# Decoder layer with 16-head cross-attention followed by a mixture of experts

A Trainium2 kernel in raw Bass, and a series of changes to it. Each change is traced through the code, then its result is given.

The kernel writes one instruction stream per engine and orders the streams with semaphores; an all-engine barrier clears the per-batch ones between the four batches. In `attend`, `NG` = 4 head groups run over `KT` = 13 key tiles: the tensor engine writes score tiles into PSUM banks 4 to 6, the Scalar engine exponentiates them into the eight slots of `probs`, and `weigh` accumulates the weighted values in `OUT_BANK`, which `take_outputs` copies to `oT_sb` once per group. Between these tiles the same loop prepares the next batch: its keys and queries are split into bfloat16 parts, stored to `k_dram` and `q_dram`, and loaded back group by group. Meanwhile the Vector engine reduces the next head group's row maxima from chunks in banks 0 and 1. `project` normalises the heads, applies the output weights and a layer norm, and stores the rows to `x2_dram`. `mixture` then routes all rows through the experts.

## The inputs

The reference program's inputs, by name, type and shape:

~~~text
x: float32 [4, 512, 256]
ctx_1024: float32 [4, 1601, 256]
mask_Bx1xSxS2_if1: int32 [4, 1, 512, 1601]
L0_attn_W_qkv: float32 [256, 768]
L0_attn_b_qkv: float32 [768]
L0_attn_ln_w: float32 [256]
L0_attn_ln_b: float32 [256]
L0_xattn_Wq: float32 [256, 256]
L0_xattn_Wk: float32 [256, 256]
L0_xattn_Wv: float32 [256, 256]
L0_xattn_Wo: float32 [256, 256]
L0_xattn_bo: float32 [256]
L0_ffn_router_w: float32 [64, 256]
L0_ffn_correction_bias: float32 [64]
L0_ffn_up_w: float32 [64, 256, 128]
L0_ffn_down_w: float32 [64, 128, 256]
L0_ffn_shared_up_w: float32 [256, 512]
L0_ffn_shared_down_w: float32 [512, 256]
~~~

## The kernel

This version passes the check below. Parts that the changes do not touch are left out, as marked.

~~~python
import concourse.bass as bass
from concourse import mybir
from contextlib import ExitStack
F32, BF16, I32 = mybir.dt.float32, mybir.dt.bfloat16, mybir.dt.int32
F32R = mybir.dt.float32r
ALU, ACT, AX = mybir.AluOpType, mybir.ActivationFunctionType, mybir.AxisListType
P = 128
B, T, D = 4, 512, 256
S2 = 1601
H, HD = 16, 16
SPAN = 64
E, I_MOE, I_SHARED = 64, 128, 512
EXPERTS = E + I_SHARED // I_MOE
G, TOPK_GROUP, K_TOP = 8, 4, 8
ROUTE_SCALE = 2.5
EPS = 1e-5
MASKED = -1e20
LOWEST = -1e30
DC = D // P
TT = T // P
NT = B * TT
KT = -(-S2 // P)
KW = [min(P, S2 - P * k) for k in range(KT)]
CHUNKS = [(c, min(512, S2 - c)) for c in range(0, S2, 512)]
GH = 4
NG = H // GH
TERMS = [(0, 0), (0, 1), (0, 2), (1, 0), (1, 1), (2, 0)]
ROWS = len(TERMS) * HD
MROWS = 3
K_ROWS = [(0, 3, 0), (3, 2, 0), (5, 1, 0)]
Q_ROWS = [(0, 3, 0), (3, 2, 1), (5, 1, 2)]
PASSES = [(a, w, c) for a, w in ((0, 0), (0, 1), (1, 0)) for c in range(DC)]
MAX_CHUNKS = [(c, min(401, S2 - c)) for c in range(0, S2, 401)]
GROUP_CHUNKS = len(MAX_CHUNKS) * TT * GH
WEIGH_LAG = 2
PRING = 8
SRING = 3
OUT_BANK = 7
PROJ = [(False, 0, c, w) for c, w in CHUNKS] + [(True, m, 0, T) for m in range(DC)] + [(False, 1, c, w) for c, w in CHUNKS]
PIECES = len(PROJ)
STEPS = ([("qk", m) for m in range(2 * DC)] + [("v", 0), ("v", 1), ("band", 0), ("band", 1), ("o", 0), ("o", 1)]
         + [("piece", i, *PROJ[i]) for i in range(4)] + [("x1T", 0), ("x1T", 1)]
         + [("piece", i, *PROJ[i]) for i in range(4, PIECES)]
         + [("vx", i) for i in range(-(-KT // 2))] + [("any", 0)])
PIECE_STEPS = [n for n, step in enumerate(STEPS) if step[0] == "piece"]
STEP_BANKS = [2, 3]
FIRST_BANKS = [2, 3, 4, 5, 6, 7]
EARLY = PIECE_STEPS[-1] + 1
STEPS_AT = {}
for _n in range(len(STEPS)):
    STEPS_AT.setdefault(1 + _n * 8 // 5 if _n < EARLY else 36 + 2 * (_n - EARLY), []).append(_n)
NORM_PARTS = 7
NORMS_AT = 1 + 9 * 8 // 5 + 2
MAX_SPAN = [(0, 11), (2, 11), (2, 11), (3, 13)]
def semaphores(ctx, nc, names):
    return {n: ctx.enter_context(nc.semaphore(n)) for n in names.split()}
def as_range(sems):
    numbers = sorted(s.num for s in sems)
    assert numbers == list(range(numbers[0], numbers[0] + len(numbers)))
    return range(numbers[0], numbers[-1] + 1)
def decoder_layer(nc, x, xT, ctxT, mask, w_qkv, b_qkv, ln_w, ln_b, wqT, wkT, wvT, woT, bo,
                  router_wT, correction, up_w, down_w, out):
    k_dram = nc.dram_tensor("k_dram", (B, ROWS, H, S2), BF16).ap()
    q_dram = nc.dram_tensor("q_dram", (B, ROWS, H, T), BF16).ap()
    x2_dram = nc.dram_tensor("x2_dram", (B * T, D), F32).ap()
    with ExitStack() as ctx:
        ident = ctx.enter_context(nc.sbuf_tensor("ident", [P, P], F32))
        ident_bf = ctx.enter_context(nc.sbuf_tensor("ident_bf", [P, P], BF16))
        ps = ctx.enter_context(nc.psum_tensor("ps", [P, 8, 512], F32))
        attention(nc, ident, ident_bf, ps, k_dram, q_dram, x2_dram, x, xT, ctxT, mask,
                  w_qkv, b_qkv, ln_w, ln_b, wqT, wkT, wvT, woT, bo)
        mixture(nc, x2_dram, ident, ps, router_wT, correction, up_w, down_w, out)
def attention(nc, ident, ident_bf, ps, k_dram, q_dram, x2_dram, x, xT, ctxT, mask,
              w_qkv, b_qkv, ln_w, ln_b, wqT, wkT, wvT, woT, bo):
    with ExitStack() as ctx:
        def sb(name, shape, dt=F32):
            return ctx.enter_context(nc.sbuf_tensor(name, shape, dt))
# ... lines 78 to 128 left out
        with nc.Block(no_gpsimd_drain=True) as block:
            @block.sync
            def _(sp):
                for dst, src in ((w_qkv_sb, w_qkv), (wq_sb, wqT), (wk_sb, wkT), (wv_sb, wvT), (wo_sb, woT)):
                    sp.dma_start(dst[:], src.rearrange("(c p) n -> p c n", p=P)).then_inc(s_weights, 16)
                with nc.allow_non_contiguous_dma(reason="512 bias values, once"):
                    sp.dma_start(qk_bias[:], b_qkv[0:2 * D].rearrange("(c p) -> p c", p=P)).then_inc(s_weights, 16)
                for dst, src in ((v_bias, b_qkv[2 * D:3 * D]), (lnw_sb, ln_w), (lnb_sb, ln_b), (bo_sb, bo)):
                    sp.dma_start(dst[:], src.rearrange("(a n) -> a n", a=1).to_broadcast([P, D])).then_inc(s_weights, 16)
                sp.wait_ge(s_weights, 16 * 10)
            @block.gpsimd
            def _(pool):
                nc.gpsimd.memset(ident[:], 0.0).then_inc(s_ident0, 1)
                nc.gpsimd.memset(band[:], 1.0 / (D * SPAN) ** 0.5).then_inc(s_ident0, 1)
                nc.gpsimd.memset(power[:], -0.5).then_inc(s_ident0, 1)
                pool.wait_ge(s_ident0, 2)
                nc.gpsimd.affine_select(out=ident[:], in_=ident[:], compare_op=ALU.not_equal, fill=1.0,
                                        base=0, pattern=[[-1, P]], channel_multiplier=1).then_inc(s_ident, 1)
                nc.gpsimd.affine_select(out=band[:], in_=band[:], compare_op=ALU.is_ge, fill=0.0,
                                        base=0, pattern=[[1, 2 * P]], channel_multiplier=-1).then_inc(s_const, 1)
                pool.wait_ge(s_const, 1)
                nc.gpsimd.affine_select(out=band[:], in_=band[:], compare_op=ALU.is_ge, fill=0.0,
                                        base=SPAN - 1, pattern=[[-1, 2 * P]], channel_multiplier=1).then_inc(s_const, 1)
                pool.wait_ge(s_const, 2)
            @block.vector
            def _(dve):
                nc.vector.memset(v_aug[:], 1.0).then_inc(s_ones, 1)
                nc.vector.memset(k_aug[ROWS:ROWS + MROWS, :, :, :], 1.0).then_inc(s_ones, 1)
                dve.wait_ge(s_ident, 1)
                nc.vector.tensor_copy(ident_bf[:], ident[:]).then_inc(s_ones, 1)
                nc.vector.memset(ones_bf[:], 1.0).then_inc(s_ones, 1)
                nc.vector.memset(ps[:, OUT_BANK, :], 0.0).then_inc(s_ones, 1)
                dve.wait_ge(s_ones, 5)
        per_batch = semaphores(
# ... lines 163 to 167 left out
        S = per_batch
        s_store = [S["s_store0"], S["s_store1"], S["s_store2"]]
        s_kl = [S["s_kl0"], S["s_kl1"]]
        class Link:
            def __init__(self, dve):
                self.dve, self.n = dve, 0
            def __call__(self, ins):
                self.n += 1
                ins.then_inc(S["s_dve"], 1)
                self.dve.wait_ge(S["s_dve"], self.n)
        def norm_stats(link, dve, src):
            for t in range(TT):
                nc.vector.bn_stats(stats[:, t, :], src[:, t, :]).then_inc(S["s_dve"], 1)
                link.n += 1
            dve.wait_ge(S["s_dve"], link.n)
# ... lines 183 to 185 left out
            dve.wait_ge(S["s_dve"], link.n)
            nc.vector.tensor_scalar(ve[:], mv[:, :, 1], EPS, None, ALU.add).then_inc(S["s_var"], 1)
        def norm_apply(link, dve, count, src, dst):
            dve.wait_ge(S["s_rstd"], count)
            for t in range(TT):
# ... lines 191 to 194 left out
        def rsqrt(pool, n):
            pool.wait_ge(S["s_var"], n + 1)
            nc.gpsimd.tensor_tensor(rstd[:], ve[:], power[:], ALU.pow).then_inc(S["s_rstd"], 1)
        def bcast_rows(ap, n):
            return ap.rearrange("p (a d) -> p a d", a=1).to_broadcast([P, n, ap.shape[1]])
        def taken(n):
# ... lines 201 to 266 left out
        def act_step(act, n, banks):
# ... lines 268 to 285 left out
            else:
                nc.scalar.copy(v_next[0:KW[2 * i], 2 * i, :], ps[0:KW[2 * i], bk, 0:D]).then_inc(S["s_vx_sb"], 1)
        def act_second(act, n):
            i, w = STEPS[n][1], STEPS[n][5]
            act.wait_ge(S["s_rest"], i + 1)
            nc.scalar.copy(parts[:, 1, i % SRING, 0:w], rest[:, i % 2, 0:w]).then_inc(S["s_second"], 1)
        def pool_third(pool, i):
            w = STEPS[PIECE_STEPS[i]][5]
            pool.wait_ge(S["s_second"], i + 1)
            nc.gpsimd.tensor_tensor(parts[:, 2, i % SRING, 0:w], rest[:, i % 2, 0:w],
                                    parts[:, 1, i % SRING, 0:w], ALU.subtract).then_inc(S["s_third"], 1)
        def pool_mask(pool, t):
            pool.wait_ge(S["s_mask"], 16 * (t + 1))
            nc.gpsimd.tensor_scalar(bias_next[:, t, :], mask_sb[:], 0.0, MASKED,
                                    ALU.is_equal, ALU.mult).then_inc(S["s_bias"], 1)
        def dve_step(dve, link, n, banks):
# ... lines 302 to 321 left out
            elif kind == "any":
                dve.wait_ge(S["s_step"], n + 1)
                link(nc.vector.tensor_reduce(lowest_sum[:], ps[0:1, bk, 0:MAX_CHUNKS[0][1]], AX.X, ALU.min))
                nc.vector.tensor_scalar(any_masked[:], lowest_sum[:], 0.0, None, ALU.is_lt).then_inc(S["s_flag"], 1)
        def dve_norms(dve, link, part):
            if part == 0:
# ... lines 328 to 337 left out
            elif part == 5:
                norm_stats(link, dve, u_sb)
            else:
                norm_apply(link, dve, 2, u_sb, x1_next)
                nc.vector.engine_nop().then_inc(S["s_x1"], 1)
        def load_rows(sp, row, mask_row):
            sp.dma_start(xT_sb[:], xT[:, row].rearrange("(c p) t -> p c t", p=P)).then_inc(S["s_x"], 16)
            sp.dma_start(x_sb[:], x[row, :].rearrange("(t p) d -> p t d", p=P)).then_inc(S["s_x"], 16)
            load_mask(sp, mask_row, 0)
        def load_ctx(sp, row):
            sp.dma_start(ctx_sb[:], ctxT[row, :].rearrange("(c p) n -> p c n", p=P)).then_inc(S["s_ctx"], 16)
        def load_mask(sp, mask_row, t):
            if t:
                sp.wait_ge(S["s_bias"], t)
            sp.dma_start(mask_sb[:], mask[mask_row(t), :]).then_inc(S["s_mask"], 16)
        def store_piece(sp, i, batch):
            is_q, m, c0, w = STEPS[PIECE_STEPS[i]][2:]
            sp.wait_ge(S["s_third"], i + 1)
            for row, count, part in (Q_ROWS if is_q else K_ROWS):
                dst = (q_dram if is_q else k_dram)[batch].rearrange("a (i p) h n -> (a i) (p h) n", p=HD)
                src = parts[:, part:part + count, i % SRING, 0:w] if not is_q else \
                    parts[:, part:part + 1, i % SRING, 0:w].to_broadcast([P, count, w])
                sp.dma_start(dst[row:row + count, m * P:(m + 1) * P, c0:c0 + w].rearrange("i r n -> r i n"),
                             src).then_inc(s_store[i % SRING], 16)
        def stores_done(sp):
            for s in range(SRING):
                sp.wait_ge(s_store[s], 16 * 3 * len(range(s, PIECES, SRING)))
        def load_group(sp, g, slot, batch):
            for dst, src in ((k_aug, k_dram), (q_aug, q_dram)):
                sp.dma_start(dst[0:ROWS, slot, :, :], src[batch, :, g * GH:(g + 1) * GH, :].rearrange("a r h n -> (a r) h n")).then_inc(s_kl[slot], 16)
        def pe_max(pe, n, slot):
            part, j, t = n % 4, n // 4 % GH, n // 16 % TT
            if n >= 2:
                pe.wait_ge(S["s_max_taken"], n - 1)
            if n % GROUP_CHUNKS == 0 and n:
                pe.wait_ge(S["s_mr"], n // GROUP_CHUNKS)
            c0, w = MAX_CHUNKS[part]
            nc.tensor.matmul(ps[:, n % 2, 0:w], q_aug[0:ROWS, slot, j, t * P:(t + 1) * P],
                             k_aug[0:ROWS, slot, j, c0:c0 + w], start=True, stop=True).then_inc(S["s_max"], 1)
        def dve_max(dve, n, terms):
            part, j, t = n % 4, n // 4 % GH, n // 16 % TT
            c0, w = MAX_CHUNKS[part]
            dve.wait_ge(S["s_max"], n + 1)
            nc.vector.tensor_tensor_reduce(
                out=ps[:, n % 2, 0:w], in0=ps[:, n % 2, 0:w], in1=terms[:, t, c0:c0 + w], scale=1.0, scalar=LOWEST,
                op0=ALU.add, op1=ALU.max, accum_out=mx[:, part, t * GH + j:t * GH + j + 1]).then_inc(S["s_max_taken"], 1)
        def dve_max_parts(dve, link, count):
            dve.wait_ge(S["s_max_taken"], count * GROUP_CHUNKS)
            if count > 1:
                dve.wait_ge(S["s_mT"], count - 1)
            link(nc.vector.tensor_tensor(m_two[:], mx[:, 0:2, :], mx[:, 2:4, :], ALU.max))
            link(nc.vector.tensor_tensor(m_full[:], m_two[:, 0, :], m_two[:, 1, :], ALU.max))
            link(nc.vector.tensor_scalar(m_parts[:, :, 0], m_full[:], -1.0, None, ALU.mult))
            link(nc.vector.scalar_tensor_tensor(out=m_rest[:], in0=m_full[:], scalar=-1.0, in1=m_parts[:, :, 0],
                                                op0=ALU.mult, op1=ALU.subtract))
            link(nc.vector.tensor_copy(m_parts[:, :, 1], m_rest[:]))
            nc.vector.tensor_tensor(m_parts[:, :, 2], m_rest[:], m_parts[:, :, 1], ALU.subtract).then_inc(S["s_mp"], 1)
            dve.wait_ge(S["s_mp"], count)
        max_rows = ps[ROWS:ROWS + MROWS, 0:2, :].rearrange("p a b -> p (a b)").bitcast(BF16)
        def pe_max_rows(pe, count):
            pe.wait_ge(S["s_mp"], count)
            for j in range(GH):
                for t in range(TT):
                    c0 = j * T + t * P
                    last = nc.tensor.transpose(max_rows[:, c0:c0 + P], m_parts[:, t * GH + j, :], ident_bf[:])
            last.then_inc(S["s_mT"], 1)
        def act_max_rows(act, count, slot):
            act.wait_ge(S["s_mT"], count)
            nc.scalar.copy(q_aug[ROWS:ROWS + MROWS, slot, :, :].rearrange("p a b -> p (a b)"), max_rows).then_inc(S["s_mr"], 1)
        def attend(batch, row, mask_row, ctx_row, next_batch, following):
            groups_max = NG if following else NG - 1
            def chunk_range(g, k):
                first, last = MAX_SPAN[g]
                if g >= groups_max or not first <= k < last:
                    return range(0)
                a, z = (GROUP_CHUNKS * (k + d - first) // (last - first) for d in (0, 1))
                return range(g * GROUP_CHUNKS + a, g * GROUP_CHUNKS + z)
            with nc.Block(no_gpsimd_drain=True) as block:
                @block.sync
                def _(sp):
                    if following:
                        load_rows(sp, row, mask_row)
                        load_ctx(sp, ctx_row)
                        for t in range(1, TT - 1):
                            load_mask(sp, mask_row, t)
                    def group(g):
                        sp.wait_ge(S["s_st"], GH * KT * (g - 1))
                        if g > 2:
                            sp.wait_ge(S["s_max"], GROUP_CHUNKS * (g - 2))
                        load_group(sp, g % NG, g % 2, next_batch if g == NG else batch)
                    group(2)
                    if following:
                        load_mask(sp, mask_row, TT - 1)
                        for i in range(4):
                            store_piece(sp, i, next_batch)
                    group(3)
                    if following:
                        for i in range(4, PIECES):
                            store_piece(sp, i, next_batch)
                        stores_done(sp)
                        group(4)
                @block.tensor
                def _(pe):
                    def score_tile(n, masked):
                        g, k, j = n // (KT * GH), n // GH % KT, n % GH
                        if n % (KT * GH) == 0 and g:
                            pe.wait_ge(S["s_mr"], g)
                        if n >= 3:
                            pe.wait_ge(S["s_exp"], n - 2)
                        bk, w = 4 + n % 3, KW[k]
                        for t in range(TT if masked else 0):
                            nc.tensor.matmul(ps[0:w, bk, t * P:(t + 1) * P], bias[:, t, k * P:k * P + w], ident_bf[:],
                                             start=(t == 0), stop=False, skip_group_check=True)
                        last = nc.tensor.matmul(ps[0:w, bk, :], k_aug[:, g % 2, j, k * P:k * P + w], q_aug[:, g % 2, j, :],
                                                start=not masked, stop=True, skip_group_check=masked)
                        last.then_inc(S["s_st"], 1)
                    def weigh(n):
                        g, k, j = n // (KT * GH), n // GH % KT, n % GH
                        if k == 0 and j == 0 and g:
                            pe.wait_ge(S["s_oTs"], g)
                        pe.wait_ge(S["s_exp"], n + 1)
                        nc.tensor.matmul(ps[32 * j:32 * j + HD + 1, OUT_BANK, :], v_aug[0:KW[k], k, g * GH + j, :],
                                         probs[0:KW[k], n % PRING, :], start=(k == 0), stop=(k == KT - 1)).then_inc(S["s_pv"], 1)
                    def groups(masked):
                        done = 0
                        for g in range(NG):
                            for k in range(KT):
                                i = g * KT + k
                                chunks = list(chunk_range(g, k))
                                if chunks and k == MAX_SPAN[g][0] and g:
                                    pe.wait_ge(s_kl[(g + 1) % 2], 32 * (2 if g == 3 else 1))
                                for j in range(GH):
                                    upto = min(i * GH + 4 + j, NG * KT * GH)
                                    while done < upto:
                                        score_tile(done, masked)
                                        done += 1
                                    for n in chunks[len(chunks) * j // GH:len(chunks) * (j + 1) // GH]:
                                        pe_max(pe, n, (g + 1) % 2)
                                    if i * GH + j >= WEIGH_LAG:
                                        weigh(i * GH + j - WEIGH_LAG)
                                if g < groups_max and k == MAX_SPAN[g][1]:
                                    pe_max_rows(pe, g + 1)
                                for n in STEPS_AT.get(i, ()) if following else ():
                                    pe_step(pe, n, STEP_BANKS)
                        for n in range(NG * KT * GH - WEIGH_LAG, NG * KT * GH):
                            weigh(n)
                        if following:
                            pe_max_rows(pe, NG)
                    flag = pe.value_load(any_masked[0:1, 0:1], min_val=0, max_val=1)
                    with pe.If(flag > 0):
                        groups(masked=True)
                    with pe.Else():
                        groups(masked=False)
                @block.scalar
                def _(act):
                    def take_outputs(g):
                        act.wait_ge(S["s_pv"], (g + 1) * KT * GH)
                        nc.scalar.copy(oT_sb[:, g, :], ps[:, OUT_BANK, :]).then_inc(S["s_oTs"], 1)
                    for g in range(NG):
                        for k in range(KT):
                            i = g * KT + k
                            if g < NG - 1 and k == MAX_SPAN[g][1] + 1:
                                act_max_rows(act, g + 1, (g + 1) % 2)
                            for j in range(GH):
                                n = i * GH + j
                                act.wait_ge(S["s_st"], n + 1)
                                if n >= PRING:
                                    act.wait_ge(S["s_pv"], n - PRING + 1)
                                nc.scalar.activation(probs[0:KW[k], n % PRING, :], ps[0:KW[k], 4 + n % 3, :], ACT.Exp,
                                                     scale=HD ** -0.5).then_inc(S["s_exp"], 1)
                            if k == 0 and g:
                                take_outputs(g - 1)
                            if following:
                                for n in STEPS_AT.get(i - 1, ()):
                                    act_step(act, n, STEP_BANKS)
                                for n in STEPS_AT.get(i - 3, ()):
                                    if STEPS[n][0] == "piece":
                                        act_second(act, n)
                    take_outputs(NG - 1)
                    if following:
                        act_max_rows(act, NG, 0)
                @block.gpsimd
                def _(pool):
                    if following:
                        for t in range(TT - 1):
                            pool_mask(pool, t)
                        rsqrt(pool, 0)
                        for i in range(2):
                            pool_third(pool, i)
                        rsqrt(pool, 1)
                        for i in range(2, 4):
                            pool_third(pool, i)
                        pool_mask(pool, TT - 1)
                        for i in range(4, PIECES):
                            pool_third(pool, i)
                @block.vector
                def _(dve):
                    link = Link(dve)
                    for g in range(NG):
                        for k in range(KT):
                            i = g * KT + k
                            for n in chunk_range(g, k):
                                if g == NG - 1 and n % GROUP_CHUNKS == 0:
                                    dve.wait_ge(S["s_bias"], TT)
                                dve_max(dve, n, bias if g < NG - 1 else bias_next)
                            if g < groups_max and k == MAX_SPAN[g][1] - 1:
                                dve_max_parts(dve, link, g + 1)
                            if following:
                                for n in STEPS_AT.get(i - 2, ()):
                                    dve_step(dve, link, n, STEP_BANKS)
                                if 0 <= i - NORMS_AT < NORM_PARTS:
                                    dve_norms(dve, link, i - NORMS_AT)
                    if following:
                        dve_step(dve, link, len(STEPS) - 1, STEP_BANKS)
        def hand_over(act):
            nc.scalar.copy(v_aug[:, 0:KT - 1, :, 0:HD], v_next[:, 0:KT - 1, :].rearrange("p k (h d) -> p k h d", h=H)).then_inc(S["s_next"], 1)
            nc.scalar.copy(v_aug[0:KW[-1], KT - 1, :, 0:HD],
                           v_next[0:KW[-1], KT - 1, :].rearrange("p (h d) -> p h d", h=H)).then_inc(S["s_next"], 1)
        def hand_over_rest(act):
            nc.scalar.copy(bias[:].rearrange("p t n -> p (t n)"), bias_next[:].rearrange("p t n -> p (t n)")).then_inc(S["s_next"], 1)
            nc.scalar.copy(x1_sb[:].rearrange("p t d -> p (t d)"), x1_next[:].rearrange("p t d -> p (t d)")).then_inc(S["s_next"], 1)
            act.wait_ge(S["s_next"], 4)
        def project(row, next_batch, following):
            with nc.Block(no_gpsimd_drain=True) as block:
                @block.sync
                def _(sp):
                    if following:
                        load_group(sp, 1, 1, next_batch)
                    sp.wait_ge(S["s_x2"], 1)
                    sp.dma_start(x2_dram[row, :].rearrange("(t p) d -> p t d", p=P), x2_sb).then_inc(S["s_x2_out"], 16)
                    if following:
                        sp.wait_ge(s_kl[1], 32 * 2)
                    sp.wait_ge(S["s_x2_out"], 16)
                @block.tensor
                def _(pe):
                    for t in range(TT):
                        for g in range(NG):
                            last = nc.tensor.transpose(ps[:, t, g * P:(g + 1) * P], oT_sb[:, g, t * P:(t + 1) * P], ident[:])
                        last.then_inc(S["s_tr"], 1)
                    for t in range(TT):
                        pe.wait_ge(S["s_on"], t + 1)
                        for c in range(DC):
                            last = nc.tensor.transpose(ps[:, 4 + t, c * P:(c + 1) * P], on_sb[:, t, c * P:(c + 1) * P], ident[:])
                        last.then_inc(S["s_tr2"], 1)
                    for t in range(TT):
                        pe.wait_ge(S["s_onT"], t + 1)
                        for c in range(DC):
                            last = nc.tensor.matmul(ps[:, t, 0:D], onT_sb[:, c, t * P:(t + 1) * P], wo_sb[:, c, :],
                                                    start=(c == 0), stop=(c == DC - 1))
                        last.then_inc(S["s_y"], 1)
                @block.scalar
                def _(act):
                    if following:
                        hand_over(act)
                    for t in range(TT):
                        act.wait_ge(S["s_tr2"], t + 1)
                        nc.scalar.copy(onT_sb[:, :, t * P:(t + 1) * P],
                                       ps[:, 4 + t, 0:D].rearrange("p (c q) -> p c q", c=DC)).then_inc(S["s_onT"], 1)
                    if following:
                        act.wait_ge(S["s_residual"], 1)
                        hand_over_rest(act)
                @block.gpsimd
                def _(pool):
                    rsqrt(pool, 2 if following else 0)
                @block.vector
                def _(dve):
                    link = Link(dve)
                    link.n = DVE_ATTEND + (DVE_PREPARE if following else -5)
                    for t in range(TT):
                        dve.wait_ge(S["s_tr"], t + 1)
                        heads = ps[:, t, :].rearrange("p (h d) -> p h d", h=H)
                        link(nc.vector.reciprocal(rsum[:, t, :], heads[:, :, HD]))
                        nc.vector.tensor_tensor(on_sb[:, t, :].rearrange("p (h d) -> p h d", h=H), heads[:, :, 0:HD],
                                                rsum[:, t, :].rearrange("p (h a) -> p h a", a=1).to_broadcast([P, H, HD]),
                                                ALU.mult).then_inc(S["s_on"], 1)
                    for t in range(TT):
                        dve.wait_ge(S["s_y"], t + 1)
                        link(nc.vector.tensor_tensor(u_sb[:, t, :], ps[:, t, 0:D], bo_sb[:], ALU.add))
                    nc.vector.tensor_tensor(u_sb[:], u_sb[:], x1_sb[:], ALU.add).then_inc(S["s_residual"], 1)
                    dve.wait_ge(S["s_residual"], 1)
                    norm_stats(link, dve, u_sb)
                    norm_apply(link, dve, 3 if following else 1, u_sb, x2_sb)
                    nc.vector.engine_nop().then_inc(S["s_x2"], 1)
        with nc.Block(no_gpsimd_drain=True) as block:
            @block.sync
            def _(sp):
                def mask_row(t):
                    return slice(t * P, (t + 1) * P)
                load_rows(sp, slice(0, T), mask_row)
                load_ctx(sp, slice(0, D))
                for t in range(1, 2):
                    load_mask(sp, mask_row, t)
                for i in range(6):
                    store_piece(sp, i, slice(0, 1))
                load_mask(sp, mask_row, 2)
                for i in range(6, PIECES):
                    store_piece(sp, i, slice(0, 1))
                stores_done(sp)
                for g in range(2):
                    load_group(sp, g, g, slice(0, 1))
                load_mask(sp, mask_row, 3)
                for slot in range(2):
                    sp.wait_ge(s_kl[slot], 32)
            @block.tensor
            def _(pe):
                for n in range(len(STEPS) - 1):
                    pe_step(pe, n, FIRST_BANKS)
                pe.wait_ge(s_kl[0], 32)
                for n in range(GROUP_CHUNKS):
                    pe_max(pe, n, 0)
                pe_max_rows(pe, 1)
                pe_step(pe, len(STEPS) - 1, FIRST_BANKS)
            @block.scalar
            def _(act):
                for n in range(len(STEPS)):
                    act_step(act, n, FIRST_BANKS)
                    if n and STEPS[n - 1][0] == "piece":
                        act_second(act, n - 1)
                act.wait_ge(S["s_vx_sb"], -(-KT // 2))
                hand_over(act)
                act_max_rows(act, 1, 0)
                act.wait_ge(S["s_bias"], TT)
                hand_over_rest(act)
            @block.gpsimd
            def _(pool):
                pool_mask(pool, 0)
                rsqrt(pool, 0)
                rsqrt(pool, 1)
                for i in range(4):
                    pool_third(pool, i)
                pool_mask(pool, 1)
                for i in range(4, PIECES):
                    pool_third(pool, i)
                pool_mask(pool, 2)
                pool_mask(pool, 3)
            @block.vector
            def _(dve):
                link = Link(dve)
                for n in range(len(STEPS) - 1):
                    dve_step(dve, link, n, FIRST_BANKS)
                    if STEPS[n][:2] == ("o", 1):
                        for part in range(NORM_PARTS):
                            dve_norms(dve, link, part)
                for n in range(GROUP_CHUNKS):
                    if n % 16 == 0:
                        dve.wait_ge(S["s_bias"], n // 16 + 1)
                    dve_max(dve, n, bias_next)
                dve_max_parts(dve, link, 1)
                dve_step(dve, link, len(STEPS) - 1, FIRST_BANKS)
        nc.all_engine_barrier(sems_to_clear=as_range(per_batch.values()))
        with nc.Fori(0, B - 1) as b:
            attend(bass.ds(b, 1), bass.ds(b * T + T, T), lambda t: bass.ds(b * T + (T + t * P), P),
                   bass.ds(b * D + D, D), bass.ds(b + 1, 1), following=True)
            project(bass.ds(b * T, T), bass.ds(b + 1, 1), following=True)
            nc.all_engine_barrier(sems_to_clear=as_range(per_batch.values()))
        attend(slice(B - 1, B), None, None, None, None, following=False)
        project(slice((B - 1) * T, B * T), None, following=False)
DVE_NORM = 3 * TT
DVE_PREPARE = 2 * DVE_NORM + 3 + 1
DVE_ATTEND = 5 * NG
def mixture(nc, x2_dram, ident, ps, router_wT, correction, up_w, down_w, out):
    with ExitStack() as ctx:
        def sb(name, shape, dt=F32):
            return ctx.enter_context(nc.sbuf_tensor(name, shape, dt))
# ... lines 702 to 728 left out
        S = semaphores(ctx, nc, "r_x0 r_x1 r_x2 r_x3 r_load r_const0 r_const r_router r_xT r_xTs r_xTl r_logit r_exp r_dve "
                                "s_wu0 s_wu1 s_wd0 s_wd1 s_up_hi s_up_lo s_down_hi s_down_lo s_up s_relu s_square s_h_hi s_h_lo "
                                "s_y2 s_y_free s_var2 s_rstd2 s_final s_store")
        with nc.Block(no_gpsimd_drain=True) as block:
            @block.sync
            def _(sp):
                for q in range(B):
                    sp.dma_start(x2[:, q * TT:(q + 1) * TT, :],
                                 x2_dram[q * T:(q + 1) * T, :].rearrange("(t p) d -> p t d", p=P)).then_inc(S[f"r_x{q}"], 16)
                sp.dma_start(router_sb[:], router_wT.rearrange("(c p) n -> p c n", p=P)).then_inc(S["r_load"], 16)
                sp.dma_start(corr_sb[:], correction.rearrange("(a n) -> a n", a=1).to_broadcast([P, E])).then_inc(S["r_load"], 16)
            @block.gpsimd
            def _(pool):
                nc.gpsimd.memset(lower[:], 1.0).then_inc(S["r_const0"], 1)
                nc.gpsimd.memset(power[:], -0.5).then_inc(S["r_const0"], 1)
                nc.gpsimd.memset(combine[:], 1.0).then_inc(S["r_const0"], 1)
                pool.wait_ge(S["r_const0"], 3)
                nc.gpsimd.affine_select(out=lower[:], in_=lower[:], compare_op=ALU.is_gt, fill=0.0,
                                        base=0, pattern=[[1, G], [-1, G]], channel_multiplier=0).then_inc(S["r_const"], 1)
            @block.tensor
            def _(pe):
                for t in range(NT):
                    if t % TT == 0:
                        pe.wait_ge(S[f"r_x{t // TT}"], 16)
                    if t >= 4:
                        pe.wait_ge(S["r_xTl"], t - 3)
                    for c in range(DC):
                        last = nc.tensor.transpose(ps[:, 4 + t % 4, c * P:(c + 1) * P], x2[:, t, c * P:(c + 1) * P], ident[:])
                    last.then_inc(S["r_xT"], 1)
                pe.wait_ge(S["r_load"], 32)
                pe.wait_ge(S["r_router"], 2)
                for t in range(NT):
                    pe.wait_ge(S["r_xTl"], t + 1)
                    for n, (a, w, c) in enumerate(PASSES):
                        last = nc.tensor.matmul(ps[:, t // 8, (t % 8) * E:(t % 8 + 1) * E], x2T[:, a, c, t * P:(t + 1) * P],
                                                router_hl[:, w, c, :], start=(n == 0), stop=(n == len(PASSES) - 1))
                last.then_inc(S["r_logit"], 1)
            @block.scalar
            def _(act):
                for t in range(NT):
                    act.wait_ge(S["r_xT"], t + 1)
                    nc.scalar.copy(x2T[:, 0, :, t * P:(t + 1) * P],
                                   ps[:, 4 + t % 4, 0:D].rearrange("p (c q) -> p c q", c=DC)).then_inc(S["r_xTs"], 1)
                act.wait_ge(S["r_logit"], 1)
                nc.scalar.activation(work[:].rearrange("p t e -> p (t e)"), ps[:, 0:2, :].rearrange("p a b -> p (a b)"),
                                     ACT.Exp, scale=-1.0).then_inc(S["r_exp"], 1)
            @block.vector
            def _(dve):
                n = [0]
                def link(ins):
                    n[0] += 1
                    ins.then_inc(S["r_dve"], 1)
                    dve.wait_ge(S["r_dve"], n[0])
                def by_group(ap):
                    return ap[:].rearrange("p t (g e) -> p (t g) e", g=G)
                def over(ap, k):
                    return ap.rearrange("p (n a) -> p n a", a=1).to_broadcast([P, ap.shape[1], k])
                dve.wait_ge(S["r_load"], 32)
# ... lines 787 to 830 left out
        PAIRS = NT // 2
# ... lines 832 to 834 left out
        LOOPS = EXPERTS // 2
        with nc.Block(no_gpsimd_drain=True) as block:
            @block.sync
            def _(sp):
                def load_up(k, s):
                    sp.dma_start(w_in[:, s:s + 1, 0:D].rearrange("p s (c i) -> p s c i", c=DC), up_v[:, k, :, :]).then_inc(s_wu[s], 16)
                def load_down(k, s):
                    sp.dma_start(w_in[:, s:s + 1, D:2 * D], down_v[:, k, :]).then_inc(s_wd[s], 16)
                for s in range(2):
                    load_up(slice(s, s + 1), s)
                    load_down(slice(s, s + 1), s)
                with sp.Fori(1, LOOPS) as i:
                    for s in range(2):
                        sp.wait_ge(S["s_up_lo"], i * 2 + (s - 1))
                        load_up(bass.ds(i * 2 + s, 1), s)
                        sp.wait_ge(S["s_down_lo"], i * 2 + (s - 1))
                        load_down(bass.ds(i * 2 + s, 1), s)
                out_v = out.rearrange("(t p) d -> p t d", p=P)
                for q in range(4):
                    sp.wait_ge(S["s_final"], 4 * q + 4)
                    sp.dma_start(out_v[:, 4 * q:4 * q + 4, :], result[:, 4 * q:4 * q + 4, :]).then_inc(S["s_store"], 16)
                sp.wait_ge(S["s_store"], 64)
            @block.tensor
            def _(pe):
                def up(k, s, first=False):
                    pe.wait_ge(S["s_up_lo"], k + 1)
                    for q in range(4):
# ... lines 862 to 890 left out
            def _(act):
                def up_high(k, s, load, first=False):
                    act.wait_ge(s_wu[s], load * 16)
                    if not first:
                        act.wait_ge(S["s_up"], k * 4 - 4)
                    nc.scalar.copy(w_hl[:, s, 0, 0:D], w_in[:, s, 0:D]).then_inc(S["s_up_hi"], 1)
# ... lines 897 to 901 left out
                def high(k, s, q):
                    act.wait_ge(S["s_square"], k * 4 + (q + 1))
                    nc.scalar.copy(h2[:, s, 0, q * 512:(q + 1) * 512], hs[:, q, :]).then_inc(S["s_h_hi"], 1)
                def down_high(k, s, load, first):
# ... lines 906 to 908 left out
                    nc.scalar.copy(w_hl[:, s, 0, D:2 * D], w_in[:, s, D:2 * D]).then_inc(S["s_down_hi"], 1)
                def hidden(k, s, load, first=False):
                    relu(k, 0, first)
                    relu(k, 1, first)
# ... lines 913 to 933 left out
            def _(pool):
                def low(k, s, columns, s_high, s_low):
                    pool.wait_ge(s_high, k + 1)
                    nc.gpsimd.tensor_tensor(w_hl[:, s, 1, columns], w_in[:, s, columns], w_hl[:, s, 0, columns].bitcast(F32),
                                            ALU.subtract).then_inc(s_low, 1)
                def up_low(k, s):
                    low(k, s, slice(0, D), S["s_up_hi"], S["s_up_lo"])
                def square(k, s, first=False):
                    for q in range(4):
                        pool.wait_ge(S["s_relu"], k * 4 + (q + 1))
                        if not first:
                            pool.wait_ge(S["s_h_lo"], k * 4 + (q - 3))
                        nc.gpsimd.tensor_tensor(hs[:, q, :], hr[:, q, :], hr[:, q, :], ALU.mult).then_inc(S["s_square"], 1)
                    low(k, s, slice(D, 2 * D), S["s_down_hi"], S["s_down_lo"])
                up_low(0, 0)
                up_low(1, 1)
                square(0, 0, first=True)
                with pool.Fori(1, LOOPS) as i:
                    up_low(i * 2, 0)
                    square(i * 2 - 1, 1)
                    up_low(i * 2 + 1, 1)
                    square(i * 2, 0)
                square(EXPERTS - 1, 1)
                pool.wait_ge(S["s_var2"], 1)
                nc.gpsimd.tensor_tensor(rstd[:], ve[:], power[:], ALU.pow).then_inc(S["s_rstd2"], 1)
            @block.vector
            def _(dve):
# ... lines 961 to 989 left out
                def counted(ins):
                    base[0] += 1
                    ins.then_inc(S["r_dve"], 1)
# ... lines 993 to 997 left out
                dve.wait_ge(S["r_dve"], base[0])
                nc.vector.tensor_scalar(ve[:], mv[:, :, 1], EPS, None, ALU.add).then_inc(S["s_var2"], 1)
                dve.wait_ge(S["s_rstd2"], 1)
                for t in range(NT):
                    nc.vector.tensor_scalar(result[:, t, :], x2[:, t, :], mv[:, t, 0:1], rstd[:, t:t + 1],
                                            ALU.subtract, ALU.mult).then_inc(S["s_final"], 1)
DVE_ROUTE = 19 + 2 * NT + 7
def kernel(x, ctx_1024, mask_Bx1xSxS2_if1, L0_attn_W_qkv, L0_attn_b_qkv, L0_attn_ln_w, L0_attn_ln_b,
# ... lines 1006 to 1013 left out
    def by_width(w):
        return np.asarray(w).reshape(H, HD, D).transpose(2, 1, 0).reshape(D, D)
# ... lines 1016 to 1028 left out
    for name, a in given.items():
        a = np.ascontiguousarray(a)
        arrays[f"in_{name}"] = a
        args.append(nc.dram_tensor(f"in_{name}", a.shape, mybir.dt.from_np(a.dtype), kind="ExternalInput").ap())
    args.append(nc.dram_tensor("out_dram", (B * T, D), F32, kind="ExternalOutput").ap())
# ... lines 1034 to 1037 left out
~~~

## The check

Each version is built for the chip and then run in the instruction-level simulator with its race detector on. The run must end, and the outputs must be finite and agree with the reference within bounds. A version can fail by a data race (a PSUM bank conflict among them), a semaphore race, a deadlock, NaN or inf, wrong values, a read of memory that it has not written, or a refusal by the build. The simulator fills memory that was never written with NaN and refuses most reads of bytes that still belong to an earlier tile.

## Change 1, to the kernel above

~~~diff
--- before.py
+++ after.py
@@ -501,8 +501,8 @@
                             for j in range(GH):
                                 n = i * GH + j
                                 act.wait_ge(S["s_st"], n + 1)
-                                if n >= PRING:
-                                    act.wait_ge(S["s_pv"], n - PRING + 1)
+                                if n >= PRING and n % GH == 0:
+                                    act.wait_ge(S["s_pv"], (n - PRING) // GH + 1)
                                 nc.scalar.activation(probs[0:KW[k], n % PRING, :], ps[0:KW[k], 4 + n % 3, :], ACT.Exp,
                                                      scale=HD ** -0.5).then_inc(S["s_exp"], 1)
                             if k == 0 and g:
@@ -522,10 +522,8 @@
                         for t in range(TT - 1):
                             pool_mask(pool, t)
                         rsqrt(pool, 0)
-                        for i in range(2):
-                            pool_third(pool, i)
                         rsqrt(pool, 1)
-                        for i in range(2, 4):
+                        for i in range(4):
                             pool_third(pool, i)
                         pool_mask(pool, TT - 1)
                         for i in range(4, PIECES):
~~~

The change makes the Scalar engine wait on `s_pv` only at every fourth tile, for a count divided by `GH`, and moves `rsqrt(pool, 1)` ahead of the first two `pool_third` calls in `attend`. Two things are to be checked: whether each `probs` slot has been read by `weigh` before the next `ACT.Exp` overwrites it, and whether the second `s_var` increment can arrive before any `s_third` increment.

`weigh(n - 8)` is the last reader of the slot that tile `n` overwrites. The pass `i * GH + j = n - 6` issues it, and `score_tile(n)` is issued three passes later. The Trainium skill's page "TensorE: Matmul & The Clock Gate" states that matmuls complete in program order, so `act.wait_ge(S["s_st"], n + 1)` already covers that read.

`pool_third(0)` now stands behind `rsqrt(pool, 1)`, which waits for `s_var` at 2. That count comes from `norm_stats` in part 5 of `dve_norms`, at `i` = 17 + 5 = 22. Piece 2 is step 12, at 20 in `STEPS_AT`: the Scalar engine takes it at 21, the Vector engine at 22, ahead of `dve_norms`. It reuses slot 0 of `rest[:, i % 2, 0:w]`, which is free only after `pool_third(0)`, and that read is announced by `s_third` alone.

The refilling line is left out. A refill on the Vector engine precedes part 5. One on the Scalar engine would withhold the exponentials of 22, hence `score_tile(91)`, the chunks behind it and `dve_max` before part 5. So `s_third` at 1 needs `s_var` at 2, which needs `s_third` at 1; `store_piece(0)` waits with them.

Verdict: it deadlocks.

Result: the version deadlocked.

~~~text
DeadlockException: Deadlock detected!
simulate(): machine quiescent with 65 timeline(s) still parked — deadlock:
  core 0 I-12674: parked on SemWait { wait: SyncWait { sync_type: semaphore, id: 117, ant_name: Some("s_third"), wait_mode: sem_ge_imm, wait_value: Some(1), wait_reg: None }, receive_overhead_ns: 0 }
  core 0 I-12952: parked on DeviceAcquire { device: Engine { engine: DVE, component: WAIT_STAGE }, role: OTHER, parts: DeviceParts { mask: 65535, mode: 0 } }
  core 0 I-4208: parked on DeviceAcquire { device: Engine { engine: PE, component: WAIT_STAGE }, role: OTHER, parts: DeviceParts { mask: 65535, mode: 0 } }
  core 0 I-4208: parked on SemWait { wait: SyncWait { sync_type: semaphore, id: 136, ant_name: Some("s_exp"), wait_mode: sem_ge_imm, wait_value: Some(93), wait_reg: None }, receive_overhead_ns: 29 }
[cut]
~~~

## Change 2, to the kernel above

~~~diff
--- before.py
+++ after.py
@@ -32,7 +32,6 @@
 PASSES = [(a, w, c) for a, w in ((0, 0), (0, 1), (1, 0)) for c in range(DC)]
 MAX_CHUNKS = [(c, min(401, S2 - c)) for c in range(0, S2, 401)]
 GROUP_CHUNKS = len(MAX_CHUNKS) * TT * GH
-WEIGH_LAG = 2
 PRING = 8
 SRING = 3
 OUT_BANK = 7
@@ -377,6 +376,8 @@
         def dve_max(dve, n, terms):
             part, j, t = n % 4, n // 4 % GH, n // 16 % TT
             c0, w = MAX_CHUNKS[part]
+            if n >= 1:
+                dve.wait_ge(S["s_max_taken"], n)
             dve.wait_ge(S["s_max"], n + 1)
             nc.vector.tensor_tensor_reduce(
                 out=ps[:, n % 2, 0:w], in0=ps[:, n % 2, 0:w], in1=terms[:, t, c0:c0 + w], scale=1.0, scalar=LOWEST,
@@ -451,13 +452,15 @@
                         last = nc.tensor.matmul(ps[0:w, bk, :], k_aug[:, g % 2, j, k * P:k * P + w], q_aug[:, g % 2, j, :],
                                                 start=not masked, stop=True, skip_group_check=masked)
                         last.then_inc(S["s_st"], 1)
-                    def weigh(n):
-                        g, k, j = n // (KT * GH), n // GH % KT, n % GH
-                        if k == 0 and j == 0 and g:
+                    def weigh(g, k):
+                        pe.wait_ge(S["s_exp"], (g * KT + k + 1) * GH)
+                        if k == 0 and g:
                             pe.wait_ge(S["s_oTs"], g)
-                        pe.wait_ge(S["s_exp"], n + 1)
-                        nc.tensor.matmul(ps[32 * j:32 * j + HD + 1, OUT_BANK, :], v_aug[0:KW[k], k, g * GH + j, :],
-                                         probs[0:KW[k], n % PRING, :], start=(k == 0), stop=(k == KT - 1)).then_inc(S["s_pv"], 1)
+                        for j in range(GH):
+                            n = (g * KT + k) * GH + j
+                            last = nc.tensor.matmul(ps[32 * j:32 * j + HD + 1, OUT_BANK, :], v_aug[0:KW[k], k, g * GH + j, :],
+                                                    probs[0:KW[k], n % PRING, :], start=(k == 0), stop=(k == KT - 1))
+                        last.then_inc(S["s_pv"], 1)
                     def groups(masked):
                         done = 0
                         for g in range(NG):
@@ -473,14 +476,11 @@
                                         done += 1
                                     for n in chunks[len(chunks) * j // GH:len(chunks) * (j + 1) // GH]:
                                         pe_max(pe, n, (g + 1) % 2)
-                                    if i * GH + j >= WEIGH_LAG:
-                                        weigh(i * GH + j - WEIGH_LAG)
+                                weigh(g, k)
                                 if g < groups_max and k == MAX_SPAN[g][1]:
                                     pe_max_rows(pe, g + 1)
                                 for n in STEPS_AT.get(i, ()) if following else ():
                                     pe_step(pe, n, STEP_BANKS)
-                        for n in range(NG * KT * GH - WEIGH_LAG, NG * KT * GH):
-                            weigh(n)
                         if following:
                             pe_max_rows(pe, NG)
                     flag = pe.value_load(any_masked[0:1, 0:1], min_val=0, max_val=1)
@@ -491,7 +491,7 @@
                 @block.scalar
                 def _(act):
                     def take_outputs(g):
-                        act.wait_ge(S["s_pv"], (g + 1) * KT * GH)
+                        act.wait_ge(S["s_pv"], (g + 1) * KT)
                         nc.scalar.copy(oT_sb[:, g, :], ps[:, OUT_BANK, :]).then_inc(S["s_oTs"], 1)
                     for g in range(NG):
                         for k in range(KT):
@@ -501,8 +501,8 @@
                             for j in range(GH):
                                 n = i * GH + j
                                 act.wait_ge(S["s_st"], n + 1)
-                                if n >= PRING:
-                                    act.wait_ge(S["s_pv"], n - PRING + 1)
+                                if n >= PRING and n % GH == 0:
+                                    act.wait_ge(S["s_pv"], (n - PRING) // GH + 1)
                                 nc.scalar.activation(probs[0:KW[k], n % PRING, :], ps[0:KW[k], 4 + n % 3, :], ACT.Exp,
                                                      scale=HD ** -0.5).then_inc(S["s_exp"], 1)
                             if k == 0 and g:
~~~

The change weighs four tiles at once after their exponentials, increments `s_pv` once per four with its waits rescaled, and adds a wait on `s_max_taken` to `dve_max`. Two things are to be checked: whether the waits on `s_exp`, `s_pv`, `s_st` and `s_oTs` can always be met without a cycle, and whether each `s_pv` count covers all four reads of the `probs` slots to be overwritten.

With `i = g * KT + k`, pass `i` of the tensor engine issues score tiles up to `4i + 6`, or 207 in the last one, then `weigh(g, k)`. Before the last pass, `score_tile(4i + 6)` already waits for `s_exp` at `4i + 4`, the count that `weigh` asks for. Those four exponentials need `s_st` up to `4i + 4`, from tiles issued by then, and `s_pv` at `i - 1`, given by pass `i - 2`. At `k == 0`, `take_outputs(g - 1)` directly follows the four exponentials and needs `s_pv` at `13g`, which the earlier passes give; then `s_oTs` reaches `g`. The last copy needs 52, and 52 passes increment 52 times. The added `s_max_taken` wait asks for `n` increments from `n` reductions ahead in the same queue. Every wait points backwards.

At `n = 4i` the `s_pv` wait is for `(4i - 8) // 4 + 1 = i - 1`. Pass `i - 2` read tiles `4i - 8` to `4i - 5`, whose slots modulo 8 are those of `4i` to `4i + 3`. Its increment sits on the fourth matmul, and matmuls complete in program order, so all four reads are over. The other three exponentials follow in the same strict FIFO.

Verdict: it passes the check.

Result: the version passed the check.

## Change 3, on top of change 2

~~~diff
--- before.py
+++ after.py
@@ -59,8 +59,8 @@
     return range(numbers[0], numbers[-1] + 1)
 def decoder_layer(nc, x, xT, ctxT, mask, w_qkv, b_qkv, ln_w, ln_b, wqT, wkT, wvT, woT, bo,
                   router_wT, correction, up_w, down_w, out):
-    k_dram = nc.dram_tensor("k_dram", (B, ROWS, H, S2), BF16).ap()
-    q_dram = nc.dram_tensor("q_dram", (B, ROWS, H, T), BF16).ap()
+    k_dram = nc.dram_tensor("k_dram", (ROWS, H, S2), BF16).ap()
+    q_dram = nc.dram_tensor("q_dram", (ROWS, H, T), BF16).ap()
     x2_dram = nc.dram_tensor("x2_dram", (B * T, D), F32).ap()
     with ExitStack() as ctx:
         ident = ctx.enter_context(nc.sbuf_tensor("ident", [P, P], F32))
@@ -349,11 +349,11 @@
             if t:
                 sp.wait_ge(S["s_bias"], t)
             sp.dma_start(mask_sb[:], mask[mask_row(t), :]).then_inc(S["s_mask"], 16)
-        def store_piece(sp, i, batch):
+        def store_piece(sp, i):
             is_q, m, c0, w = STEPS[PIECE_STEPS[i]][2:]
             sp.wait_ge(S["s_third"], i + 1)
             for row, count, part in (Q_ROWS if is_q else K_ROWS):
-                dst = (q_dram if is_q else k_dram)[batch].rearrange("a (i p) h n -> (a i) (p h) n", p=HD)
+                dst = (q_dram if is_q else k_dram).rearrange("(i p) h n -> i (p h) n", p=HD)
                 src = parts[:, part:part + count, i % SRING, 0:w] if not is_q else \
                     parts[:, part:part + 1, i % SRING, 0:w].to_broadcast([P, count, w])
                 sp.dma_start(dst[row:row + count, m * P:(m + 1) * P, c0:c0 + w].rearrange("i r n -> r i n"),
@@ -361,9 +361,9 @@
         def stores_done(sp):
             for s in range(SRING):
                 sp.wait_ge(s_store[s], 16 * 3 * len(range(s, PIECES, SRING)))
-        def load_group(sp, g, slot, batch):
+        def load_group(sp, g, slot):
             for dst, src in ((k_aug, k_dram), (q_aug, q_dram)):
-                sp.dma_start(dst[0:ROWS, slot, :, :], src[batch, :, g * GH:(g + 1) * GH, :].rearrange("a r h n -> (a r) h n")).then_inc(s_kl[slot], 16)
+                sp.dma_start(dst[0:ROWS, slot, :, :], src[:, g * GH:(g + 1) * GH, :]).then_inc(s_kl[slot], 16)
         def pe_max(pe, n, slot):
             part, j, t = n % 4, n // 4 % GH, n // 16 % TT
             if n >= 2:
@@ -405,7 +405,7 @@
         def act_max_rows(act, count, slot):
             act.wait_ge(S["s_mT"], count)
             nc.scalar.copy(q_aug[ROWS:ROWS + MROWS, slot, :, :].rearrange("p a b -> p (a b)"), max_rows).then_inc(S["s_mr"], 1)
-        def attend(batch, row, mask_row, ctx_row, next_batch, following):
+        def attend(row, mask_row, ctx_row, following):
             groups_max = NG if following else NG - 1
             def chunk_range(g, k):
                 first, last = MAX_SPAN[g]
@@ -425,16 +425,16 @@
                         sp.wait_ge(S["s_st"], GH * KT * (g - 1))
                         if g > 2:
                             sp.wait_ge(S["s_max"], GROUP_CHUNKS * (g - 2))
-                        load_group(sp, g % NG, g % 2, next_batch if g == NG else batch)
+                        load_group(sp, g % NG, g % 2)
                     group(2)
                     if following:
                         load_mask(sp, mask_row, TT - 1)
                         for i in range(4):
-                            store_piece(sp, i, next_batch)
+                            store_piece(sp, i)
                     group(3)
                     if following:
                         for i in range(4, PIECES):
-                            store_piece(sp, i, next_batch)
+                            store_piece(sp, i)
                         stores_done(sp)
                         group(4)
                 @block.tensor
@@ -557,12 +557,12 @@
             nc.scalar.copy(bias[:].rearrange("p t n -> p (t n)"), bias_next[:].rearrange("p t n -> p (t n)")).then_inc(S["s_next"], 1)
             nc.scalar.copy(x1_sb[:].rearrange("p t d -> p (t d)"), x1_next[:].rearrange("p t d -> p (t d)")).then_inc(S["s_next"], 1)
             act.wait_ge(S["s_next"], 4)
-        def project(row, next_batch, following):
+        def project(row, following):
             with nc.Block(no_gpsimd_drain=True) as block:
                 @block.sync
                 def _(sp):
                     if following:
-                        load_group(sp, 1, 1, next_batch)
+                        load_group(sp, 1, 1)
                     sp.wait_ge(S["s_x2"], 1)
                     sp.dma_start(x2_dram[row, :].rearrange("(t p) d -> p t d", p=P), x2_sb).then_inc(S["s_x2_out"], 16)
                     if following:
@@ -628,13 +628,13 @@
                 for t in range(1, 2):
                     load_mask(sp, mask_row, t)
                 for i in range(6):
-                    store_piece(sp, i, slice(0, 1))
+                    store_piece(sp, i)
                 load_mask(sp, mask_row, 2)
                 for i in range(6, PIECES):
-                    store_piece(sp, i, slice(0, 1))
+                    store_piece(sp, i)
                 stores_done(sp)
                 for g in range(2):
-                    load_group(sp, g, g, slice(0, 1))
+                    load_group(sp, g, g)
                 load_mask(sp, mask_row, 3)
                 for slot in range(2):
                     sp.wait_ge(s_kl[slot], 32)
@@ -686,12 +686,11 @@
                 dve_step(dve, link, len(STEPS) - 1, FIRST_BANKS)
         nc.all_engine_barrier(sems_to_clear=as_range(per_batch.values()))
         with nc.Fori(0, B - 1) as b:
-            attend(bass.ds(b, 1), bass.ds(b * T + T, T), lambda t: bass.ds(b * T + (T + t * P), P),
-                   bass.ds(b * D + D, D), bass.ds(b + 1, 1), following=True)
-            project(bass.ds(b * T, T), bass.ds(b + 1, 1), following=True)
+            attend(bass.ds(b * T + T, T), lambda t: bass.ds(b * T + (T + t * P), P), bass.ds(b * D + D, D), following=True)
+            project(bass.ds(b * T, T), following=True)
             nc.all_engine_barrier(sems_to_clear=as_range(per_batch.values()))
-        attend(slice(B - 1, B), None, None, None, None, following=False)
-        project(slice((B - 1) * T, B * T), None, following=False)
+        attend(None, None, None, following=False)
+        project(slice((B - 1) * T, B * T), following=False)
 DVE_NORM = 3 * TT
 DVE_PREPARE = 2 * DVE_NORM + 3 + 1
 DVE_ATTEND = 5 * NG
~~~

The change drops the batch dimension from `k_dram` and `q_dram`, so all batches share one copy, and removes the batch arguments from the functions that use them. Two things are to be checked: whether the reshaped patterns in `store_piece` and `load_group` address matching rows and heads, and whether every `load_group` of the current batch reads its data before `store_piece` overwrites it for the next.

`k_dram` is now `(ROWS, H, S2)`, and `"(i p) h n -> i (p h) n"` gives 6 terms by 256 rows with `p` outermost. A slice `m * P:(m + 1) * P` is eight components of all 16 heads. `load_group` takes `[96, 4, n]` for `dst[0:ROWS, slot, :, :]`, so rows and heads match.

In `attend` the sync engine issues `group(2)`, then `store_piece` 0 to 3 for the next batch, then `group(3)` for the current one. Pieces 0 to 3 are the keys with `m` = 0: components 0 to 7 of every head, including heads 12 to 15 that `group(3)` loads. Take piece 1, columns 512 to 1023, counted on `s_store[1]`. `group(3)` waits for `s_st` at 104 and `s_max` at 64, and neither counts that store, whose `parts` slot is first reused by piece 4, at 26 in `STEPS_AT`, after tile 103 of `i` = 25; `stores_done` comes afterwards. The Trainium skill's page "DMA: Bandwidth & Descriptors" states that one queue does not order a DMA's read after an earlier DMA's write.

So the load of `k_dram` races with that store. The second fault stands even once the stores have landed: group 3 would receive components 0 to 7 of the next batch's keys. The unordered read is met first, when that load runs.

Verdict: it fails with a data race.

Result: the version failed with a data race.

~~~text
RaceCondition: Single-core race (core 0)
READ(k_dram) without proper synchronization with prior op WRITE(k_dram) that updates s_store1 to 16, but this READ only waited on s_store1 >= 0 since its last clear or decrement (144 increments before that are not counted). Both are SDMA packets (numbered per (queue, engine) ring, over the whole run, in the order their producers registered them): prior is packets on HWDGE queue of SP (qSPDynamicHW) engines 0,1,2,3,4,5,6,7,8,9,10,11,12,13,14,15 (#63 on engine 0); current is packets on HWDGE queue of SP (qSPDynamicHW) engines 0,1,2,3,4,5,6,7,8,9,10,11,12,13,14,15 (#72 on engine 0): the two DMAs  [cut]
[cut]
~~~

## Change 4, on top of change 2

~~~diff
--- before.py
+++ after.py
@@ -376,8 +376,6 @@
         def dve_max(dve, n, terms):
             part, j, t = n % 4, n // 4 % GH, n // 16 % TT
             c0, w = MAX_CHUNKS[part]
-            if n >= 1:
-                dve.wait_ge(S["s_max_taken"], n)
             dve.wait_ge(S["s_max"], n + 1)
             nc.vector.tensor_tensor_reduce(
                 out=ps[:, n % 2, 0:w], in0=ps[:, n % 2, 0:w], in1=terms[:, t, c0:c0 + w], scale=1.0, scalar=LOWEST,
~~~

The change removes from `dve_max` the wait on `s_max_taken` for the Vector engine's own preceding reduction. Two things are to be checked: whether consecutive `tensor_tensor_reduce` instructions touch no common bytes of `ps` or `mx` without another wait between them, and whether the `s_max_taken` waits in `pe_max` and `dve_max_parts` still cover every reduction they depend on.

`dve_max(n)` reads and writes `ps[:, n % 2, 0:w]`, reads `terms`, and writes the `mx` column given by `part` and `t * GH + j`. For `n` and `n + 1` the banks are 0 and 1 in turn, and `part = n % 4` differs, so neighbours share no bytes of `ps` or `mx`. The same bank returns at `n + 2`. That reduction waits for `s_max` at `n + 3`, hence for `pe_max(n + 2)`, and `pe_max(n + 2)` waits for `s_max_taken` at `n + 1`, which counts reductions 0 to `n`. The chain through the tensor engine orders the reuse.

Within a group the 64 values of `n` name 64 different columns of `mx`. Columns return only at `n + 64`, after `dve_max_parts` has read them: its first `link` waits for the instruction that reads `mx` to complete.

The consumers keep their own counts. `pe_max(n)` asks for `n - 1` increments, so reductions 0 to `n - 2`, the last of which used its bank. `dve_max_parts` asks for `count * GROUP_CHUNKS`, which is 64 for group 0 and includes every column it reads. The Vector queue is a strict FIFO with one increment per reduction, so the removed wait carried none of this order.

Verdict: it passes the check.

Result: the version passed the check.

## Change 5, to the kernel above

~~~diff
--- before.py
+++ after.py
@@ -501,8 +501,8 @@
                             for j in range(GH):
                                 n = i * GH + j
                                 act.wait_ge(S["s_st"], n + 1)
-                                if n >= PRING:
-                                    act.wait_ge(S["s_pv"], n - PRING + 1)
+                                if n >= PRING and n % GH == 0:
+                                    act.wait_ge(S["s_pv"], (n - PRING) // GH + 1)
                                 nc.scalar.activation(probs[0:KW[k], n % PRING, :], ps[0:KW[k], 4 + n % 3, :], ACT.Exp,
                                                      scale=HD ** -0.5).then_inc(S["s_exp"], 1)
                             if k == 0 and g:
~~~

The change makes the Scalar engine wait on `s_pv` only at every fourth tile, for `(n - PRING) // GH + 1` instead of `n - PRING + 1`. Two things are to be checked: whether the remaining waits, `s_st` included, order each `ACT.Exp` after the `weigh` that read its `probs` slot, and whether the three tiles without an `s_pv` wait are ordered likewise.

Tile `n` writes `probs` slot `n % 8`, last read by `weigh(n - 8)`. `s_pv` still rises once per tile, so at `n` = 12 the new count is 2 where five reads precede: the `s_pv` waits alone no longer cover the slot. The tensor stream does. Pass `m = i * GH + j` issues `score_tile(m + 3)` and later `weigh(m - 2)`. `score_tile(n)` belongs to pass `n - 3` and `weigh(n - 8)` to pass `n - 6`, three passes earlier. Matmuls complete in program order, and each score tile's last matmul raises `s_st`. Hence `act.wait_ge(S["s_st"], n + 1)` is met only after `weigh(n - 8)` has read its slot.

That `s_st` wait stands unconditionally before every `ACT.Exp`, so tiles with `n % GH` of 1, 2 or 3 have it as well. For `n` = 9 it waits for `score_tile(9)` in pass 6, and `weigh(1)` was issued in pass 3.

The remaining waits cannot hang: `(n - PRING) // GH + 1` never exceeds `n - 7`, and `s_pv` has reached `n - 7` before `score_tile(n)` ends. `take_outputs` keeps its count of 52 per group.

Verdict: it passes the check.

Result: the version passed the check.
